# Start-up of the attention FM kernel: when the embedding table is loaded, which engine joins it with the linear weights, and where the constants are built

A Trainium2 kernel in raw Bass, reviewed for correctness before it was run.

## The reference

~~~python
import numpy as np
import jax
import jax.numpy as jnp
def _softmax(x, axis=-1):
    return jax.nn.softmax(x, axis=axis)
def _gelu(x):
    return jax.nn.gelu(x, approximate=True)
def _silu(x):
    return jax.nn.silu(x)
def _sigmoid(x):
    return jax.nn.sigmoid(x)
def _layernorm(x, axis=-1, eps=1e-05):
    m = jnp.mean(x, axis=axis, keepdims=True)
    v = jnp.var(x, axis=axis, keepdims=True)
    return (x - m) / jnp.sqrt(v + eps)
def _scatter_add(tgt, idx, src, axis=0):
    return tgt.at[idx].add(src)
def _segment_sum(src, seg, n):
    return jax.ops.segment_sum(src, seg, n)
kernel_name = 'mk_rec_standalone_d1_rec_r8_4e0ca1'
def setup_inputs(seed: int=0):
    np.random.seed(seed)
    _w = jnp.asarray
    def _rec_inputs():
        import jax
        import jax.numpy as jnp
        _rk = jax.random.key(seed)
        r_x = jnp.stack([jax.random.randint(jax.random.fold_in(jax.random.fold_in(_rk, 1), 0), (2048,), 72, 99964, jnp.int32), jax.random.randint(jax.random.fold_in(jax.random.fold_in(_rk, 1), 1), (2048,), 78, 99917, jnp.int32), jax.random.randint(jax.random.fold_in(jax.random.fold_in(_rk, 1), 2), (2048,), 131, 99898, jnp.int32), jax.random.randint(jax.random.fold_in(jax.random.fold_in(_rk, 1), 3), (2048,), 78, 99862, jnp.int32), jax.random.randint(jax.random.fold_in(jax.random.fold_in(_rk, 1), 4), (2048,), 17, 99945, jnp.int32), jax.random.randint(jax.random.fold_in(jax.random.fold_in(_rk, 1), 5), (2048,), 152, 99949, jnp.int32), jax.random.randint(jax.random.fold_in(jax.random.fold_in(_rk, 1), 6), (2048,), 81, 99775, jnp.int32), jax.random.randint(jax.random.fold_in(jax.random.fold_in(_rk, 1), 7), (2048,), 79, 99885, jnp.int32), jax.random.randint(jax.random.fold_in(jax.random.fold_in(_rk, 1), 8), (2048,), 71, 99987, jnp.int32), jax.random.randint(jax.random.fold_in(jax.random.fold_in(_rk, 1), 9), (2048,), 29, 99954, jnp.int32), jax.random.randint(jax.random.fold_in(jax.random.fold_in(_rk, 1), 10), (2048,), 28, 99945, jnp.int32), jax.random.randint(jax.random.fold_in(jax.random.fold_in(_rk, 1), 11), (2048,), 55, 99939, jnp.int32), jax.random.randint(jax.random.fold_in(jax.random.fold_in(_rk, 1), 12), (2048,), 18, 99907, jnp.int32), jax.random.randint(jax.random.fold_in(jax.random.fold_in(_rk, 1), 13), (2048,), 3, 99946, jnp.int32), jax.random.randint(jax.random.fold_in(jax.random.fold_in(_rk, 1), 14), (2048,), 6, 99946, jnp.int32), jax.random.randint(jax.random.fold_in(jax.random.fold_in(_rk, 1), 15), (2048,), 190, 99935, jnp.int32), jax.random.randint(jax.random.fold_in(jax.random.fold_in(_rk, 1), 16), (2048,), 96, 99865, jnp.int32), jax.random.randint(jax.random.fold_in(jax.random.fold_in(_rk, 1), 17), (2048,), 20, 99964, jnp.int32), jax.random.randint(jax.random.fold_in(jax.random.fold_in(_rk, 1), 18), (2048,), 45, 99917, jnp.int32), jax.random.randint(jax.random.fold_in(jax.random.fold_in(_rk, 1), 19), (2048,), 32, 99942, jnp.int32), jax.random.randint(jax.random.fold_in(jax.random.fold_in(_rk, 1), 20), (2048,), 1, 99938, jnp.int32), jax.random.randint(jax.random.fold_in(jax.random.fold_in(_rk, 1), 21), (2048,), 5, 99978, jnp.int32), jax.random.randint(jax.random.fold_in(jax.random.fold_in(_rk, 1), 22), (2048,), 1, 12483, jnp.int32), jax.random.randint(jax.random.fold_in(jax.random.fold_in(_rk, 1), 23), (2048,), 131, 99973, jnp.int32), jax.random.randint(jax.random.fold_in(jax.random.fold_in(_rk, 1), 24), (2048,), 46, 99986, jnp.int32), jax.random.randint(jax.random.fold_in(jax.random.fold_in(_rk, 1), 25), (2048,), 11, 12488, jnp.int32), jax.random.randint(jax.random.fold_in(jax.random.fold_in(_rk, 1), 26), (2048,), 22, 99973, jnp.int32), jax.random.randint(jax.random.fold_in(jax.random.fold_in(_rk, 1), 27), (2048,), 33, 99714, jnp.int32), jax.random.randint(jax.random.fold_in(jax.random.fold_in(_rk, 1), 28), (2048,), 39, 99987, jnp.int32), jax.random.randint(jax.random.fold_in(jax.random.fold_in(_rk, 1), 29), (2048,), 97, 99990, jnp.int32), jax.random.randint(jax.random.fold_in(jax.random.fold_in(_rk, 1), 30), (2048,), 15, 99971, jnp.int32), jax.random.randint(jax.random.fold_in(jax.random.fold_in(_rk, 1), 31), (2048,), 14, 99990, jnp.int32)], axis=0)
        return r_x
    r_x = _rec_inputs()
    def _L0_rec_setup():
        import jax, jax.numpy as jnp
        import numpy as np
        F = 32
        B = 256
        K = 64
        H = 64
        VOCAB = 12500
        key = jax.random.key(seed)
        ks = jax.random.split(key, 7)
        x = jax.random.randint(ks[0], (F, B), 0, VOCAB)
        emb_v = jax.random.normal(ks[1], (VOCAB, K), jnp.float32) * 0.05
        at_w = jax.random.normal(ks[2], (K, H), jnp.float32) * 0.1
        at_b = jnp.zeros((H,), jnp.float32)
        at_h = jax.random.normal(ks[3], (H, 1), jnp.float32) * 0.1
        p = jax.random.normal(ks[4], (K, 1), jnp.float32) * 0.1
        w0 = jnp.zeros((), jnp.float32)
        w1 = jax.random.normal(ks[5], (VOCAB, 1), jnp.float32) * 0.05
        return {'x': x, 'emb_v': emb_v, 'at_w': at_w, 'at_b': at_b, 'at_h': at_h, 'p': p, 'w0': w0, 'w1': w1}
    _L0_rec_all = _L0_rec_setup()
    _L0_rec_in = {k: v for k, v in _L0_rec_all.items() if k in ('emb_v', 'at_w', 'at_b', 'at_h', 'p', 'w0', 'w1')}
    del _L0_rec_all
    return {'r_x': r_x, 'L0_rec_emb_v': _L0_rec_in['emb_v'], 'L0_rec_at_w': _L0_rec_in['at_w'], 'L0_rec_at_b': _L0_rec_in['at_b'], 'L0_rec_at_h': _L0_rec_in['at_h'], 'L0_rec_p': _L0_rec_in['p'], 'L0_rec_w0': _L0_rec_in['w0'], 'L0_rec_w1': _L0_rec_in['w1']}
def reference(r_x, L0_rec_emb_v, L0_rec_at_w, L0_rec_at_b, L0_rec_at_h, L0_rec_p, L0_rec_w0, L0_rec_w1):
    import jax
    import jax.numpy as jnp
    def _L0_rec_ref(x, emb_v, at_w, at_b, at_h, p, w0, w1):
        import jax, jax.numpy as jnp
        import numpy as np
        F = 32
        B = 256
        K = 64
        H = 64
        VOCAB = 12500
        V = emb_v[x]
        iu, ju = np.triu_indices(F, k=1)
        VV = V[iu] * V[ju]
        hid = jax.nn.relu(jnp.einsum('pbk,kh->pbh', VV, at_w) + at_b)
        score = jnp.einsum('pbh,ho->pbo', hid, at_h)
        pooled = jnp.sum(VV * score, axis=0)
        at_fm_score = pooled @ p
        fm1 = w0 + jnp.sum(w1[x], axis=0)
        logit = at_fm_score + fm1
        prob = jax.nn.sigmoid(logit)
        return prob
    y = _L0_rec_ref(r_x, L0_rec_emb_v, L0_rec_at_w, L0_rec_at_b, L0_rec_at_h, L0_rec_p, L0_rec_w0, L0_rec_w1)
    return y
_drawn_inputs = setup_inputs
def setup_inputs(seed=0):
    import zlib
    import numpy as np
    out = dict(_drawn_inputs(seed))
    spreads = {'L0_rec_at_b': (0.0, 0.8)}
    factors = {'L0_rec_emb_v': 5.784,
     'L0_rec_at_w': 8.0,
     'L0_rec_at_h': 8.0,
     'L0_rec_p': 7.795,
     'L0_rec_w1': 7.883}
    for name, (base, spread) in spreads.items():
        noise = np.random.default_rng([zlib.crc32(name.encode()), seed]).standard_normal(out[name].shape)
        drawn = base * np.exp(spread * noise) if base else spread * noise
        out[name] = jnp.asarray(drawn.astype(out[name].dtype))
    for name, factor in factors.items():
        out[name] = (out[name] * factor).astype(out[name].dtype)
    return out
~~~

## The kernel before

This version passed the check below.

~~~python
import itertools
from contextlib import ExitStack
import concourse.bass as bass
from concourse import mybir
FIELDS, BATCH, EMB, HID, VOCAB = 32, 2048, 64, 64, 12500
QUARTERS = 4
NB = BATCH // QUARTERS
NM = NB // QUARTERS
FILL_M = 4
FILLS = NM // FILL_M
GROUP = FILL_M * QUARTERS
TILES = 2 * FILL_M
GATHERS = 2 * TILES
STEPS = FIELDS // 4
ROUNDS = 2 * STEPS
COLS = GROUP * FIELDS
ORDER = [(s, g) for s in range(STEPS) for g in range(2)]
FIRST_ORDER = [(s, g) for g in range(2) for s in range(STEPS // 2)] + ORDER[ROUNDS // 2:]
TURN_BEFORE = 8
SCORED_AFTER = {3: (-1, (6, 7)), 7: (0, (0, 1)), 11: (0, (2, 3)), 15: (0, (4, 5))}
LAST_STEPS = (6, 7)
X_SLOTS, H_SLOTS, Z_SLOTS = 4, 4, 3
ROW = EMB + 1
EMB_AT, W1_AT = (1, 0), (0, EMB)
JOINT = EMB + 2
RUN = VOCAB // 128 // 4 * 4
PIECES = 4
PIECE = RUN // PIECES
MAIN = 128 * RUN
TAIL_RUN = 4
TAIL = (VOCAB - MAIN) // TAIL_RUN
GROUP_AFTER = (0, 3, 7, 10)
PLAIN_FILLS = 2
W1_SPREAD = range(4, 4 + 2 * QUARTERS * FILL_M // 2)
def segments(s):
    n = FIELDS - 1 - 2 * s
    return [(s, FIELDS - n, n, 0), (STEPS * 2 - 1 - s, n, FIELDS - n, GROUP * n)]
def z_slot(r):
    return (r if r < TURN_BEFORE else r + 1) % Z_SLOTS
TURN_SLOT = TURN_BEFORE % Z_SLOTS
def z_before(r):
    if r == 2:
        return -3
    if r < 2:
        return r - 2
    return r - 2 if TURN_BEFORE <= r < TURN_BEFORE + 2 else r - 3
def afm_kernel(nc, r_x, emb_v, at_w, at_b, at_h, p, w0, w1, out):
    fp32, bf16 = mybir.dt.float32, mybir.dt.bfloat16
    int32, uint32 = mybir.dt.int32, mybir.dt.uint32
    ALU = mybir.AluOpType
    ACT = mybir.ActivationFunctionType
    AX = mybir.AxisListType
    table = nc.dram_tensor("table", (VOCAB, JOINT), fp32, kind="Internal").ap()
    ctx = ExitStack()
    with ctx:
        def sb(name, shape, dt=fp32):
            return ctx.enter_context(nc.sbuf_tensor(name, shape, dt))
        def ps(name, shape):
            return ctx.enter_context(nc.psum_tensor(name, shape, fp32))
        def sem(name):
            return ctx.enter_context(nc.semaphore(name))
        w_sb = sb("w_sb", [128, HID])
        bias = sb("bias", [128, 1])
        hcol = sb("hcol", [128, 1])
        pcol = sb("pcol", [128, 1])
        pmask = sb("pmask", [128, 2])
        w0_sb = sb("w0_sb", [QUARTERS, 1])
        ident = sb("ident", [128, 128])
        score_w = sb("score_w", [128, FIELDS // 2, FIELDS])
        zeros = sb("zeros", [128, COLS], bf16)
        upper = sb("upper", [128, FIELDS])
        jrow_i = sb("jrow_i", [128, FIELDS], int32)
        prow_i = sb("prow_i", [128, 1], int32)
        bits_i = sb("bits_i", [128, 4], int32)
        row_i = sb("row_i", [128, 1])
        row_q = sb("row_q", [128, 1])
        pick_Q = sb("pick_Q", [128, QUARTERS])
        pick = sb("pick", [128, 2 * QUARTERS - 1])
        idx_raw = sb("idx_raw", [128, NB], int32)
        idx = sb("idx", [128, NB], uint32)
        joint_idx = sb("joint_idx", [128, NB], uint32)
        raw = sb("raw", [128, RUN, EMB])
        raw_w1 = sb("raw_w1", [128, RUN])
        joined = sb("joined", [128, RUN, JOINT])
        tail = sb("tail", [TAIL, TAIL_RUN, JOINT])
        tail_w1 = sb("tail_w1", [TAIL, TAIL_RUN])
        rows = [sb(f"rows{i}", [128, TILES, 2, ROW]) for i in range(2)]
        V = [sb(f"V{i}", [128, 2 * GROUP, FIELDS]) for i in range(2)]
        pV = sb("pV", [128, 2 * GROUP, 2, 2, FIELDS // 2])
        X = sb("X", [128, X_SLOTS, 2, 2 * COLS])
        H = sb("H", [128, H_SLOTS, 2, 2 * COLS])
        gram = [sb(f"gram{i}", [128, GROUP, FIELDS]) for i in range(2)]
        prod = sb("prod", [128, GROUP, FIELDS])
        idx_wrap, idx_sum = [z[:, :, :].rearrange("p b j -> p (b j)") for z in (gram[0], prod)]
        part = sb("part", [128, FILLS * GROUP])
        w1_all = sb("w1_all", [128, QUARTERS, NM])
        y_sb = sb("y_sb", [QUARTERS, QUARTERS, NM])
        warm = sb("warm", [QUARTERS, 1])
        Z = ps("Z", [128, Z_SLOTS, 2, COLS])
        SG = [ps(f"SG{i}", [128, GROUP, FIELDS]) for i in range(2)]
        logit = Z[0:QUARTERS, 0:2, :, 0:NM].rearrange("a s h m -> a (s h) m")
        idx_loaded = sem("idx_loaded")
        idx_chain = sem("idx_chain")
        idx_ready = sem("idx_ready")
        w1_loaded = sem("w1_loaded")
        raw_loaded = [sem(f"raw_loaded{k}") for k in range(PIECES)]
        rows_joined = [sem(f"rows_joined{k}") for k in range(PIECES)]
        tail_loaded = sem("tail_loaded")
        w1_joined = sem("w1_joined")
        table_stored = sem("table_stored")
        w_loaded = sem("w_loaded")
        h_loaded = sem("h_loaded")
        p_loaded = sem("p_loaded")
        bias_loaded = sem("bias_loaded")
        w0_loaded = sem("w0_loaded")
        zeros_ready = sem("zeros_ready")
        iotas_ready = sem("iotas_ready")
        mask_chain = sem("mask_chain")
        consts_ready = sem("consts_ready")
        pmask_ready = sem("pmask_ready")
        score_w_cleared = sem("score_w_cleared")
        ident_cleared = sem("ident_cleared")
        ident_ready = sem("ident_ready")
        w1_first = sem("w1_first")
        first_rows = [sem(f"first_rows{g}") for g in range(2)]
        first_turned = sem("first_turned")
        first_v = sem("first_v")
        second_rows = sem("second_rows")
        rows_gathered = [sem(f"rows_gathered{i}") for i in range(2)]
        rows_turned = sem("rows_turned")
        w1_kept = sem("w1_kept")
        v_ready = sem("v_ready")
        pv_ready = sem("pv_ready")
        x_ready = sem("x_ready")
        z_ready = sem("z_ready")
        hid_ready = sem("hid_ready")
        scored = sem("scored")
        gram_ready = sem("gram_ready")
        gram_masked = sem("gram_masked")
        prod_ready = sem("prod_ready")
        part_ready = sem("part_ready")
        sigmoid_loaded = sem("sigmoid_loaded")
        logit_ready = sem("logit_ready")
        y_ready = sem("y_ready")
        y_stored = sem("y_stored")
        block = ctx.enter_context(nc.Block())
        def over_fills(eng, fill):
            fill(0, 0, True, False)
            with eng.Fori(1, FILLS - 2, 2) as t:
                fill(t, 1, False, False)
                fill(t + 1, 0, False, False)
            fill(FILLS - 1, (FILLS - 1) % 2, False, True)
        def gathered(t, parity):
            return 16 * GATHERS // 2 * (t - parity)
        def piece(dram, k):
            return dram[0:MAIN, :].rearrange("(p r) k -> p r k", p=128)[:, k * PIECE:(k + 1) * PIECE, :]
        def last_rows(dram):
            return dram[MAIN:VOCAB, :].rearrange("(p r) k -> p r k", r=TAIL_RUN)
        def load_idx(eng, q):
            eng.dma_start(idx_raw[q * FIELDS:(q + 1) * FIELDS, :], r_x[:, q * NB:(q + 1) * NB]).then_inc(idx_loaded, 16)
        def load_piece(eng, k):
            eng.dma_start(raw[:, k * PIECE:(k + 1) * PIECE, :], piece(emb_v, k)).then_inc(raw_loaded[k], 16)
        def store_piece(eng, k):
            eng.dma_start(piece(table, k), joined[:, k * PIECE:(k + 1) * PIECE, :]).then_inc(table_stored, 16)
        @block.sync
        def _(sp):
            for q in range(QUARTERS // 2):
                load_idx(sp, q)
            for k in range(PIECES):
                load_piece(sp, k)
            sp.dma_start(tail[:, :, 1:1 + EMB], last_rows(emb_v)).then_inc(tail_loaded, 16)
            sp.wait_ge(first_rows[0], 16 * GATHERS // 2)
            sp.wait_ge(w1_joined, 4)
            for k in range(PIECES):
                sp.wait_ge(rows_joined[k], 1)
                store_piece(sp, k)
            sp.wait_ge(tail_loaded, 16)
            sp.dma_start(last_rows(table), tail[:, :, :]).then_inc(table_stored, 16)
            sp.wait_ge(y_ready, 1)
            sp.dma_start(out.rearrange("(q a m) o -> a q (m o)", q=QUARTERS, a=QUARTERS), y_sb[:, :, :]).then_inc(y_stored, 16)
            sp.wait_ge(y_stored, 16)
        @block.gpsimd
        def _(pool):
            nc.gpsimd.iota(prow_i[:, :], pattern=[[0, 1]], base=0, channel_multiplier=1)
            nc.gpsimd.iota(jrow_i[:, :], pattern=[[1, FIELDS]], base=0, channel_multiplier=0).then_inc(iotas_ready, 1)
            nc.gpsimd.memset(ident[:, :], 0.0).then_inc(ident_cleared, 1)
            pool.wait_ge(ident_cleared, 1)
            nc.gpsimd.affine_select(out=ident[:, :], in_=ident[:, :], compare_op=ALU.not_equal, fill=1.0, base=0,
                                    pattern=[[-1, 128]], channel_multiplier=1).then_inc(ident_ready, 1)
            flat = table.rearrange("v (k o) -> (v k) o", o=1)
            def gather(t, paced=False):
                joint = t >= PLAIN_FILLS
                source, at_rows = (flat, joint_idx) if joint else (emb_v, idx)
                for g in range(2):
                    for m in range(FILL_M):
                        if paced and g == 0 and m == 0:
                            pool.wait_ge(scored, STEPS * (t - 3) + LAST_STEPS[0] - 1)
                        elif paced and m % 2 == 0:
                            pool.wait_ge(z_ready, ROUNDS * (t - 2) + GROUP_AFTER[2 * g + m // 2])
                        for half in range(2):
                            col = (2 * half + g) * NM + t * FILL_M + m
                            c0, c1 = (0, ROW) if joint else (EMB_AT[half], EMB_AT[half] + EMB)
                            arrived = first_rows[g] if t == 0 else second_rows if t == 1 else rows_gathered[t % 2]
                            pool.indirect_dma_start(out=rows[t % 2][:, g * FILL_M + m, half, c0:c1], out_offset=None,
                                                    in_=source,
                                                    in_offset=bass.IndirectOffsetOnAxis(ap=at_rows[:, col:col + 1], axis=0)
                                                    ).then_inc(arrived, 16)
            plain_w1 = [(Q, n) for n in range(PLAIN_FILLS * FILL_M) for Q in range(QUARTERS)]
            def gather_w1(Q, n):
                at = bass.IndirectOffsetOnAxis(ap=idx[:, Q * NM + n:Q * NM + n + 1], axis=0)
                pool.indirect_dma_start(out=w1_all[:, Q, n:n + 1], out_offset=None, in_=w1, in_offset=at
                                        ).then_inc(w1_first, 16)
            pool.wait_ge(idx_ready, 1)
            gather(0)
            pool.wait_ge(idx_ready, 2)
            gather(1)
            pool.wait_ge(idx_ready, 4)
            pool.wait_ge(table_stored, 16 * (PIECES + 1))
            pool.wait_ge(first_turned, 2)
            gather(2)
            pool.wait_ge(rows_turned, 1)
            gather(3)
            for t in range(4, FILLS):
                pool.wait_ge(rows_turned, t - 2)
                pool.wait_ge(w1_kept, 2 * (t - 1 - PLAIN_FILLS))
                gather(t, paced=True)
                if t in W1_SPREAD:
                    gather_w1(*plain_w1[W1_SPREAD.index(t)])
            for Q, n in plain_w1[len(W1_SPREAD):]:
                gather_w1(Q, n)
        @block.vector
        def _(dve):
            nc.vector.memset(zeros[:, :], 0.0).then_inc(zeros_ready, 1)
            dve.wait_ge(idx_loaded, 16 * QUARTERS)
            for k, (m0, m1) in enumerate(((0, FILL_M), (FILL_M, NM))):
                raws, wrap, total, ok = [z[:, :].rearrange("p (a m) -> p a m", a=QUARTERS)[:, :, m0:m1]
                                         for z in (idx_raw, idx_wrap, idx_sum, idx)]
                nc.vector.tensor_scalar(wrap, raws, 0.0, float(VOCAB), ALU.is_lt, ALU.mult).then_inc(idx_chain, 1)
                dve.wait_ge(idx_chain, 2 * k + 1)
                nc.vector.tensor_tensor(total, raws, wrap, ALU.add).then_inc(idx_chain, 1)
                dve.wait_ge(idx_chain, 2 * k + 2)
                nc.vector.tensor_scalar(ok, total, 0.0, float(VOCAB - 1), ALU.max, ALU.min).then_inc(idx_ready, 1)
            dve.wait_ge(idx_ready, 2)
            for half in range(2):
                cols = slice(half * 2 * NM, (half + 1) * 2 * NM)
                nc.vector.tensor_scalar(joint_idx[:, cols], idx[:, cols], float(JOINT), float(half), ALU.mult, ALU.add
                                        ).then_inc(idx_ready, 1)
            dve.wait_ge(w1_loaded, 32)
            for c in (0, 1 + EMB):
                nc.vector.tensor_copy(joined[:, :, c], raw_w1[:, :]).then_inc(w1_joined, 1)
                nc.vector.tensor_copy(tail[:, :, c], tail_w1[:, :]).then_inc(w1_joined, 1)
            for k in range(PIECES // 2):
                dve.wait_ge(raw_loaded[k], 16)
                r0, r1 = k * PIECE, (k + 1) * PIECE
                nc.vector.tensor_copy(joined[:, r0:r1, 1:1 + EMB], raw[:, r0:r1, :]).then_inc(rows_joined[k], 1)
            nc.vector.memset(score_w[:, :, :], 0.0).then_inc(score_w_cleared, 1)
            nc.vector.memset(pick[:, :], 0.0).then_inc(mask_chain, 1)
            dve.wait_ge(iotas_ready, 1)
            dve.wait_ge(mask_chain, 1)
            nc.vector.memset(pick[:, QUARTERS - 1:QUARTERS], 1.0)
            nc.vector.tensor_scalar(bits_i[:, 0:1], prow_i[:, :], 15, 1, ALU.bitwise_and, ALU.logical_shift_left)
            nc.vector.tensor_scalar(bits_i[:, 1:2], prow_i[:, :], 4, 1, ALU.logical_shift_right, ALU.bitwise_and)
            nc.vector.tensor_scalar(bits_i[:, 2:3], prow_i[:, :], 4, 2, ALU.logical_shift_right, ALU.bitwise_and)
            nc.vector.tensor_scalar(bits_i[:, 3:4], prow_i[:, :], 6, None, ALU.logical_shift_right).then_inc(mask_chain, 1)
            dve.wait_ge(mask_chain, 2)
            nc.vector.tensor_tensor(row_i[:, :], bits_i[:, 0:1], bits_i[:, 1:2], ALU.add)
            nc.vector.tensor_tensor(row_q[:, :], bits_i[:, 2:3], bits_i[:, 3:4], ALU.add).then_inc(mask_chain, 1)
            dve.wait_ge(mask_chain, 3)
            nc.vector.tensor_scalar(upper[:, :], jrow_i[:, :], row_i[:, :], None, ALU.is_gt)
            nc.vector.tensor_scalar(pick_Q[:, :], jrow_i[:, 0:QUARTERS], row_q[:, :], None, ALU.is_equal).then_inc(mask_chain, 1)
            nc.vector.memset(pmask[:, :], 0.0).then_inc(mask_chain, 1)
            def from_columns():
                dve.wait_ge(mask_chain, 5)
                dve.wait_ge(p_loaded, 32)
                for half in range(2):
                    rng = slice(64 * half, 64 * half + 64)
                    last = nc.vector.tensor_copy(pmask[rng, half:half + 1], pcol[rng, :])
                last.then_inc(pmask_ready, 1)
                dve.wait_ge(score_w_cleared, 1)
                dve.wait_ge(h_loaded, 32)
                for half in range(2):
                    rng = slice(64 * half, 64 * half + 64)
                    for slot in range(FIELDS // 2):
                        c = half * (FIELDS // 2) + slot
                        last = nc.vector.tensor_copy(score_w[rng, slot, c:c + 1], hcol[rng, :])
                last.then_inc(consts_ready, 1)
            def mask_gram(t, parity):
                dve.wait_ge(gram_ready, t + 1)
                shape = [128, GROUP, FIELDS - 1]
                nc.vector.tensor_tensor(gram[parity][:, :, 1:FIELDS], SG[parity][:, :, 1:FIELDS],
                                        upper[:, 1:FIELDS].unsqueeze(1).to_broadcast(shape), ALU.mult
                                        ).then_inc(gram_masked, 1)
            def weigh(t, parity):
                dve.wait_ge(gram_masked, t + 1)
                dve.wait_ge(scored, STEPS * (t + 1))
                nc.vector.tensor_tensor(prod[:, :, 1:FIELDS], SG[parity][:, :, 1:FIELDS], gram[parity][:, :, 1:FIELDS],
                                        ALU.mult).then_inc(prod_ready, 1)
            def sum_pairs(t):
                dve.wait_ge(prod_ready, t + 1)
                nc.vector.tensor_reduce(part[:, bass.ds(t * GROUP, GROUP)], prod[:, :, 1:FIELDS], AX.X, ALU.add
                                        ).then_inc(part_ready, 1)
            def products(t, parity, first, last):
                if not first:
                    dve.wait_ge(v_ready, t)
                for r, (s, g) in enumerate(FIRST_ORDER if first else ORDER):
                    if first and r == STEPS // 2:
                        from_columns()
                    if first and r in (0, STEPS // 2):
                        dve.wait_ge(first_v, g + 1)
                    if r == 8:
                        mask_gram(t, parity)
                    if r == 10 and not first:
                        weigh(t - 1, 1 - parity)
                    if r == 12 and not first:
                        sum_pairs(t - 1)
                    if not first:
                        dve.wait_ge(z_ready, ROUNDS * t + r - 2 * X_SLOTS + 1)
                    elif s >= X_SLOTS:
                        dve.wait_ge(z_ready, FIRST_ORDER.index((s - X_SLOTS, g)) + 1)
                    for slot, j0, nj, c0 in segments(s):
                        shape = [128, 2, GROUP, nj]
                        b0, x0 = g * GROUP, g * COLS + c0
                        vj = V[parity][:, b0:b0 + GROUP, j0:FIELDS].unsqueeze(1).to_broadcast(shape)
                        vi = V[parity][:, b0:b0 + GROUP, 2 * slot:2 * slot + 2].rearrange("p b c -> p c b")
                        xo = X[:, s % X_SLOTS, :, x0:x0 + GROUP * nj].rearrange("p c (b j) -> p c b j", j=nj)
                        last_one = nc.vector.tensor_tensor(xo, vj, vi.unsqueeze(3).to_broadcast(shape), ALU.mult)
                    last_one.then_inc(x_ready, 1)
            over_fills(dve, products)
            weigh(FILLS - 1, (FILLS - 1) % 2)
            sum_pairs(FILLS - 1)
        @block.scalar
        def _(act):
            def keep_v(t, parity):
                act.wait_ge(rows_turned, t)
                if not (isinstance(t, int) and t == 1):
                    act.wait_ge(x_ready, ROUNDS * (t - 1))
                    act.wait_ge(gram_ready, t - 1)
                nc.scalar.copy(V[parity][:, :, :], Z[:, TURN_SLOT, :, :].rearrange("p g (b f) -> p (g b) f", f=FIELDS)
                               ).then_inc(v_ready, 1)
            def keep_pv(t, parity, half):
                if isinstance(t, int) and t == 0:
                    act.wait_ge(first_v, 2)
                    act.wait_ge(pmask_ready, 1)
                else:
                    act.wait_ge(v_ready, t)
                    act.wait_ge(gram_ready, t)
                nc.scalar.activation(pV[:, :, half, :, :], V[parity][:, :, :].rearrange("p b (i c) -> p b c i", c=2),
                                     ACT.Copy, scale=pmask[:, half:half + 1]).then_inc(pv_ready, 1)
            def keep_w1(t, parity):
                for half in range(2):
                    src = rows[parity][:, :, half, W1_AT[half]].rearrange("p (g m) -> p g m", g=2)
                    nc.scalar.copy(w1_all[:, 2 * half:2 * half + 2, bass.ds(t * FILL_M, FILL_M)], src
                                   ).then_inc(w1_kept, 1)
            for q in range(QUARTERS // 2, QUARTERS):
                load_idx(nc.scalar, q)
            nc.scalar.dma_start(raw_w1[:, :], w1[0:MAIN, :].rearrange("(p r) o -> p (r o)", p=128)).then_inc(w1_loaded, 16)
            for half in range(2):
                lo, hi = half * 64, half * 64 + 64
                nc.scalar.dma_start(w_sb[lo:hi, :], at_w).then_inc(w_loaded, 16)
            for half in range(2):
                lo, hi = half * 64, half * 64 + 64
                nc.scalar.dma_start(bias[lo:hi, :], at_b.rearrange("(h o) -> h o", o=1)).then_inc(bias_loaded, 16)
                nc.scalar.dma_start(pcol[lo:hi, :], p).then_inc(p_loaded, 16)
                nc.scalar.dma_start(hcol[lo:hi, :], at_h).then_inc(h_loaded, 16)
            nc.scalar.dma_start(tail_w1[:, :], w1[MAIN:VOCAB, :].rearrange("(p r) o -> p (r o)", r=TAIL_RUN)).then_inc(w1_loaded, 16)
            nc.scalar.dma_start(w0_sb[:, :], w0.to_broadcast([QUARTERS, 1])).then_inc(w0_loaded, 16)
            for k in range(PIECES // 2, PIECES):
                act.wait_ge(raw_loaded[k], 16)
                r0, r1 = k * PIECE, (k + 1) * PIECE
                nc.scalar.copy(joined[:, r0:r1, 1:1 + EMB], raw[:, r0:r1, :]).then_inc(rows_joined[k], 1)
            act.wait_ge(ident_ready, 1)
            nc.scalar.activation(warm[:, :], ident[0:QUARTERS, 0:1], ACT.Sigmoid).then_inc(sigmoid_loaded, 1)
            def first_keep_v(g):
                act.wait_ge(first_turned, g + 1)
                nc.scalar.copy(V[0][:, g * GROUP:(g + 1) * GROUP, :], SG[1][:, :, :]).then_inc(first_v, 1)
            first_keep_v(0)
            act.wait_ge(bias_loaded, 32)
            def relus(t, parity, first, last):
                for r in range(ROUNDS):
                    if not last and not first:
                        if r == 8:
                            keep_v(t + 1, 1 - parity)
                        if r == 10:
                            keep_pv(t + 1, 1 - parity, 0)
                        if r == 12:
                            keep_w1(t + 1, 1 - parity)
                        if r == 14:
                            keep_pv(t + 1, 1 - parity, 1)
                    if first and r == STEPS // 2:
                        first_keep_v(1)
                        for half in range(2):
                            keep_pv(0, 0, half)
                    act.wait_ge(z_ready, ROUNDS * t + r + 1)
                    s, g = (FIRST_ORDER if first else ORDER)[r]
                    if g == 0 and (not first or s >= H_SLOTS):
                        act.wait_ge(scored, STEPS * t + s - H_SLOTS + 1)
                    nc.scalar.activation(H[:, s % H_SLOTS, :, COLS * g:COLS * g + COLS], Z[:, z_slot(r), :, :], ACT.Relu,
                                         bias=bias[:, 0:1]).then_inc(hid_ready, 1)
                if first:
                    keep_v(1, 1)
                    for half in range(2):
                        keep_pv(1, 1, half)
            over_fills(act, relus)
            act.wait_ge(w0_loaded, 16)
            act.wait_ge(logit_ready, 1)
            nc.scalar.activation(y_sb[:, :, :], logit,
                                 ACT.Sigmoid, bias=w0_sb[:, 0:1]).then_inc(y_ready, 1)
        @block.tensor
        def _(pe):
            def turn(t, parity):
                if isinstance(t, int) and t == 1:
                    pe.wait_ge(second_rows, 16 * GATHERS)
                else:
                    pe.wait_ge(rows_gathered[parity], gathered(t, parity))
                embs = rows[parity][:, :, :, :].rearrange("p t h k -> p t (h k)")
                for g in range(2):
                    for m in range(FILL_M):
                        last = nc.tensor.transpose(Z[:, TURN_SLOT, g, 128 * m:128 * m + 128],
                                                   embs[:, g * FILL_M + m, 1:1 + 2 * EMB], ident[:, :])
                last.then_inc(rows_turned, 1)
            def first_turn(g):
                pe.wait_ge(first_rows[g], 16 * GATHERS // 2)
                if g == 1:
                    pe.wait_ge(first_v, 1)
                embs = rows[0][:, :, :, :].rearrange("p t h k -> p t (h k)")
                banked = SG[1][:, :, :].rearrange("p b f -> p (b f)")
                for m in range(FILL_M):
                    last = nc.tensor.transpose(banked[:, 128 * m:128 * m + 128],
                                               embs[:, g * FILL_M + m, 1:1 + 2 * EMB], ident[:, :])
                last.then_inc(first_turned, 1)
            def keep_busy(n):
                for _ in range(n):
                    nc.tensor.matmul(SG[0][0:32, :, :], zeros[:, 0:32], zeros[:, :].rearrange("p (b j) -> p b j", j=FIELDS),
                                     start=True, stop=True)
            def hidden(t, r, first, last):
                pe.wait_ge(x_ready, ROUNDS * t + r + 1)
                if r == TURN_BEFORE + 2 and not first and not last:
                    pe.wait_ge(v_ready, t + 1)
                elif not first or r >= Z_SLOTS:
                    pe.wait_ge(hid_ready, ROUNDS * t + z_before(r) + 1)
                pe.nop(nofuse=True)
                s, g = (FIRST_ORDER if first else ORDER)[r]
                for half in range(2):
                    k = slice(64 * half, 64 * half + 64)
                    for par in range(2):
                        done = nc.tensor.matmul(Z[64 * par:64 * par + 64, z_slot(r), half, :], w_sb[k, :],
                                                X[k, s % X_SLOTS, par, COLS * g:COLS * g + COLS], start=True, stop=True)
                done.then_inc(z_ready, 1)
            def scores(t, parity, s):
                order = FIRST_ORDER if isinstance(t, int) and t == 0 else ORDER
                pe.wait_ge(hid_ready, ROUNDS * t + order.index((s, 1)) + 1)
                if s == 0:
                    if isinstance(t, int) and t == 0:
                        pe.wait_ge(consts_ready, 1)
                    pe.wait_ge(gram_masked, t + 1)
                for slot, j0, nj, c0 in segments(s):
                    for g in range(2):
                        for half in range(2):
                            at = 32 * (2 * g + half)
                            hid = H[:, s % H_SLOTS, half, g * COLS + c0:g * COLS + c0 + GROUP * nj]
                            last = nc.tensor.matmul(SG[parity][at:at + 32, :, j0:FIELDS], score_w[:, slot, :],
                                                    hid.rearrange("p (b j) -> p b j", j=nj),
                                                    start=(s == 0 and c0 == 0), stop=(s == STEPS - 1 and c0 > 0),
                                                    skip_group_check=True)
                last.then_inc(scored, 1)
            def grams(t, parity):
                pe.wait_ge(pv_ready, 2 * t + 2)
                if not (isinstance(t, int) and t <= 1):
                    pe.wait_ge(prod_ready, t - 1)
                for b in range(GROUP):
                    for g in range(2):
                        for half in range(2):
                            at = 32 * (2 * g + half)
                            last = nc.tensor.matmul(SG[parity][at:at + 32, b, :],
                                                    pV[:, g * GROUP + b, half, :, :].rearrange("p c i -> p (c i)"),
                                                    V[parity][:, g * GROUP + b, :], start=(b == 0), stop=(b == GROUP - 1),
                                                    skip_group_check=True)
                last.then_inc(gram_ready, 1)
            pe.wait_ge(ident_ready, 1)
            first_turn(0)
            pe.wait_ge(zeros_ready, 1)
            keep_busy(6)
            pe.wait_ge(w_loaded, 32)
            def products(t, parity, first, last):
                for r in range(ROUNDS):
                    if r == TURN_BEFORE and not first and not last:
                        pe.wait_ge(hid_ready, ROUNDS * t + TURN_BEFORE - Z_SLOTS + 1)
                        turn(t + 1, 1 - parity)
                    hidden(t, r, first, last)
                    if first and r == 3:
                        first_turn(1)
                    if first and r == 5:
                        grams(0, 0)
                    if first and r == ROUNDS - 1:
                        pe.wait_ge(hid_ready, ROUNDS - 2)
                        turn(1, 1)
                    if r in SCORED_AFTER:
                        back, steps = SCORED_AFTER[r]
                        for s in steps:
                            if back == 0:
                                scores(t, parity, s)
                            elif not first:
                                scores(t - 1, 1 - parity, s)
                    if r == ROUNDS - 1 and not last:
                        grams(t + 1, 1 - parity)
            def linear_term():
                pe.wait_ge(w1_first, 16 * QUARTERS * PLAIN_FILLS * FILL_M)
                pe.wait_ge(w1_kept, 2 * (FILLS - PLAIN_FILLS))
                pe.wait_ge(hid_ready, ROUNDS * FILLS)
                for Q in range(QUARTERS):
                    for q in range(QUARTERS):
                        rng = slice(32 * q, 32 * q + 32)
                        nc.tensor.matmul(logit[:, q, :], pick[rng, QUARTERS - 1 - Q:2 * QUARTERS - 1 - Q],
                                         w1_all[rng, Q, :], start=(Q == 0), stop=False,
                                         tile_position=(32 * q, 0), skip_group_check=True)
            over_fills(pe, products)
            for s in LAST_STEPS:
                scores(FILLS - 1, (FILLS - 1) % 2, s)
            linear_term()
            by_q = part[:, :].rearrange("p (m q) -> p q m", q=QUARTERS)
            for done, m0, m1 in ((FILLS - 1, 0, NM - FILL_M), (FILLS, NM - FILL_M, NM)):
                pe.wait_ge(part_ready, done)
                for q in range(QUARTERS):
                    last = nc.tensor.matmul(logit[:, q, m0:m1], pick_Q[:, :], by_q[:, q, m0:m1],
                                            start=False, stop=True, skip_group_check=True)
            last.then_inc(logit_ready, 1)
_INS = ["r_x", "L0_rec_emb_v", "L0_rec_at_w", "L0_rec_at_b", "L0_rec_at_h", "L0_rec_p", "L0_rec_w0", "L0_rec_w1"]
def kernel(**inputs):
    import numpy as _np
    import concourse.bacc as _bacc
    from concourse import mybir as _mybir
    from concourse.bass_utils import run_bass_kernel_spmd as _run
    nc = _bacc.Bacc("TRN2", target_bir_lowering=False, num_devices=1)
    arrays, args = {}, []
    for name in _INS:
        a = _np.ascontiguousarray(inputs[name])
        if a.ndim == 0:
            a = a.reshape(1, 1)
        arrays[f"in_{name}_dram"] = a
        args.append(nc.dram_tensor(f"in_{name}_dram", a.shape, _mybir.dt.from_np(a.dtype), kind="ExternalInput").ap())
    out = nc.dram_tensor("out_dram", (BATCH, 1), _mybir.dt.float32, kind="ExternalOutput").ap()
    afm_kernel(nc, *args, out)
    r = _run(nc, [arrays], core_ids=[0])
    return r.results[0]["out_dram"]
~~~

## The change

The change reorders start-up so that the first gathers, which feed the first products, do not compete with the bulk load of the embedding table. The sync engine holds its table loads until part of the first group has been gathered. All four joining copies move to the vector engine between the first and second halves of the first fill's early rounds, which frees the scalar engine for the first evacuation. The small mask and weight constants are built earlier, while the vector engine waits for gathered rows.

~~~diff
--- before.py
+++ after.py
@@ -165,12 +165,12 @@
         @block.sync
         def _(sp):
             for q in range(QUARTERS // 2):
                 load_idx(sp, q)
+            sp.wait_ge(first_rows[0], 16 * GATHERS // 4)
             for k in range(PIECES):
                 load_piece(sp, k)
             sp.dma_start(tail[:, :, 1:1 + EMB], last_rows(emb_v)).then_inc(tail_loaded, 16)
-            sp.wait_ge(first_rows[0], 16 * GATHERS // 2)
             sp.wait_ge(w1_joined, 4)
             for k in range(PIECES):
                 sp.wait_ge(rows_joined[k], 1)
                 store_piece(sp, k)
@@ -248,12 +248,8 @@
             dve.wait_ge(w1_loaded, 32)
             for c in (0, 1 + EMB):
                 nc.vector.tensor_copy(joined[:, :, c], raw_w1[:, :]).then_inc(w1_joined, 1)
                 nc.vector.tensor_copy(tail[:, :, c], tail_w1[:, :]).then_inc(w1_joined, 1)
-            for k in range(PIECES // 2):
-                dve.wait_ge(raw_loaded[k], 16)
-                r0, r1 = k * PIECE, (k + 1) * PIECE
-                nc.vector.tensor_copy(joined[:, r0:r1, 1:1 + EMB], raw[:, r0:r1, :]).then_inc(rows_joined[k], 1)
             nc.vector.memset(score_w[:, :, :], 0.0).then_inc(score_w_cleared, 1)
             nc.vector.memset(pick[:, :], 0.0).then_inc(mask_chain, 1)
             dve.wait_ge(iotas_ready, 1)
             dve.wait_ge(mask_chain, 1)
@@ -268,23 +264,27 @@
             dve.wait_ge(mask_chain, 3)
             nc.vector.tensor_scalar(upper[:, :], jrow_i[:, :], row_i[:, :], None, ALU.is_gt)
             nc.vector.tensor_scalar(pick_Q[:, :], jrow_i[:, 0:QUARTERS], row_q[:, :], None, ALU.is_equal).then_inc(mask_chain, 1)
             nc.vector.memset(pmask[:, :], 0.0).then_inc(mask_chain, 1)
-            def from_columns():
-                dve.wait_ge(mask_chain, 5)
-                dve.wait_ge(p_loaded, 32)
-                for half in range(2):
-                    rng = slice(64 * half, 64 * half + 64)
-                    last = nc.vector.tensor_copy(pmask[rng, half:half + 1], pcol[rng, :])
-                last.then_inc(pmask_ready, 1)
-                dve.wait_ge(score_w_cleared, 1)
-                dve.wait_ge(h_loaded, 32)
-                for half in range(2):
-                    rng = slice(64 * half, 64 * half + 64)
-                    for slot in range(FIELDS // 2):
-                        c = half * (FIELDS // 2) + slot
-                        last = nc.vector.tensor_copy(score_w[rng, slot, c:c + 1], hcol[rng, :])
-                last.then_inc(consts_ready, 1)
+            dve.wait_ge(mask_chain, 5)
+            dve.wait_ge(p_loaded, 32)
+            for half in range(2):
+                rng = slice(64 * half, 64 * half + 64)
+                last = nc.vector.tensor_copy(pmask[rng, half:half + 1], pcol[rng, :])
+            last.then_inc(pmask_ready, 1)
+            dve.wait_ge(score_w_cleared, 1)
+            dve.wait_ge(h_loaded, 32)
+            for half in range(2):
+                rng = slice(64 * half, 64 * half + 64)
+                for slot in range(FIELDS // 2):
+                    c = half * (FIELDS // 2) + slot
+                    last = nc.vector.tensor_copy(score_w[rng, slot, c:c + 1], hcol[rng, :])
+            last.then_inc(consts_ready, 1)
+            def join():
+                for k in range(PIECES):
+                    dve.wait_ge(raw_loaded[k], 16)
+                    r0, r1 = k * PIECE, (k + 1) * PIECE
+                    nc.vector.tensor_copy(joined[:, r0:r1, 1:1 + EMB], raw[:, r0:r1, :]).then_inc(rows_joined[k], 1)
             def mask_gram(t, parity):
                 dve.wait_ge(gram_ready, t + 1)
                 shape = [128, GROUP, FIELDS - 1]
                 nc.vector.tensor_tensor(gram[parity][:, :, 1:FIELDS], SG[parity][:, :, 1:FIELDS],
@@ -303,9 +303,9 @@
                 if not first:
                     dve.wait_ge(v_ready, t)
                 for r, (s, g) in enumerate(FIRST_ORDER if first else ORDER):
                     if first and r == STEPS // 2:
-                        from_columns()
+                        join()
                     if first and r in (0, STEPS // 2):
                         dve.wait_ge(first_v, g + 1)
                     if r == 8:
                         mask_gram(t, parity)
@@ -363,12 +363,8 @@
                 nc.scalar.dma_start(pcol[lo:hi, :], p).then_inc(p_loaded, 16)
                 nc.scalar.dma_start(hcol[lo:hi, :], at_h).then_inc(h_loaded, 16)
             nc.scalar.dma_start(tail_w1[:, :], w1[MAIN:VOCAB, :].rearrange("(p r) o -> p (r o)", r=TAIL_RUN)).then_inc(w1_loaded, 16)
             nc.scalar.dma_start(w0_sb[:, :], w0.to_broadcast([QUARTERS, 1])).then_inc(w0_loaded, 16)
-            for k in range(PIECES // 2, PIECES):
-                act.wait_ge(raw_loaded[k], 16)
-                r0, r1 = k * PIECE, (k + 1) * PIECE
-                nc.scalar.copy(joined[:, r0:r1, 1:1 + EMB], raw[:, r0:r1, :]).then_inc(rows_joined[k], 1)
             act.wait_ge(ident_ready, 1)
             nc.scalar.activation(warm[:, :], ident[0:QUARTERS, 0:1], ACT.Sigmoid).then_inc(sigmoid_loaded, 1)
             def first_keep_v(g):
                 act.wait_ge(first_turned, g + 1)
~~~

## The check

The check is the build for the chip, then a run in the instruction-level simulator with its race detector on. The run must end, and the outputs must be finite and agree with the reference within bounds. The ways it can end:

A. it passes
B. a data race: two accesses to the same memory (SBUF, PSUM or DRAM) that nothing orders, a PSUM bank conflict among them
C. a semaphore race: a wait that different increments can meet, or an increment or clear that is not ordered with a wait and can change what the wait sees
D. deadlock or hang: instructions wait on each other for ever, whether the build finds the cycle, the simulator stops, or the run times out
E. NaN or inf turns up in an output or on the way
F. wrong values: finite, but they differ from the reference by more than the check allows
G. a read of memory that was never written or still holds another tile's data, or an access out of bounds
H. the build refuses the kernel: no space, an operand or instruction that the hardware rules do not allow, or a check of the builder such as low-precision accumulation
I. the chip stops the program with an error

## The review, before the run

**New wait on the gathers.** This place deserves the least trust: `sp.wait_ge(first_rows[0], 16 * GATHERS // 4)`.
- With `TILES = 8` and `GATHERS = 16`, the threshold is 64.
- `gather(0)` issues `FILL_M * 2 = 8` indirect DMAs on `first_rows[0]`, each with `.then_inc(arrived, 16)`, for a total of 128.
- Pool issues all eight with no wait between them, so all can be in flight together. Nothing orders their completions.
- The value 64 can come from any four of the eight, or from partial progress of more than four. The Trainium skill (DMA: Bandwidth & Descriptors) says DMAs are not ordered by sharing an engine or queue. It also says an intermediate value of a semaphore shared by DMAs in flight does not tell what has landed.
- No data depends on this wait: `load_piece` reads `emb_v` and writes `raw`, neither touched by the gathers' destinations. The values stay right, but a detector that asks which increments satisfy a wait has an ambiguous case.

**Other DMA waits, for comparison.**
- Full counts: `idx_loaded` 64 of 64, `w1_loaded` 32 of 32, `table_stored` 80 of 80, `second_rows` 256 of 256, `w1_first` 512 of 512.
- `raw_loaded[k]` has one semaphore per piece, and `first_rows[g]` one per group.
- `rows_gathered[parity]` is reused, but each new batch waits on `rows_turned`. For t=4 Pool needs `rows_turned >= 2`, which follows the turn that consumed 256.
- The removed line waited for 128 of 128. The new wait is the only partial DMA count in the kernel. Partial counts such as those on `z_ready` and `hid_ready` come from one in-order engine each.

**`raw` and `joined`.** SP writes `raw`, and DVE reads each piece after `dve.wait_ge(raw_loaded[k], 16)`. All writers of `joined` are now on DVE. SP stores after `w1_joined >= 4` (two copies for each of two columns) and `rows_joined[k] >= 1`. Columns 0, 1:65 and 65 cover all 66, and `4 * PIECE = 96 = RUN`, so nothing unwritten is stored. Safe.

**`table`.** Five stores raise `table_stored` to 80, and Pool waits for 80 before `gather(2)`. Dropping the old full wait before the stores loses no data ordering, because the plain gathers read `emb_v`. `tail` still waits for `tail_loaded` and `w1_joined`. Safe.

**Deadlock.** SP needs gathers from `gather(0)`, which needs `idx_ready >= 1`. That needs the four index loads, two of which SP issues before its new wait. `join()` runs at r=4, after DVE has signalled the four x products that `hidden` rounds 0 to 3 use, so `first_turn(1)` does not depend on the join. ACT no longer waits on `raw_loaded`. No cycle.

**Constants.** `mask_chain` gets exactly five DVE increments before `dve.wait_ge(mask_chain, 5)`. The `pmask` and `score_w` copies follow their memsets through `mask_chain` and `score_w_cleared`. `p_loaded` and `h_loaded` wait for 32 of 32. ACT reads `pmask` after `pmask_ready`, PE reads `score_w` after `consts_ready`. `upper` is covered by the in-order wait on 5. Safe.

**Loops.** `join()` runs only under the Python condition `first and r == STEPS // 2`, so once. Loop semaphore counts are unchanged.

**PSUM, shapes and numerics.** Banks, matmul flags and operands are unchanged. The join is the same fp32 copy on another engine. The moved copies keep their partition ranges. No new SBUF allocation.

Only the ambiguous wait stays open. It would pass only if the detector takes one queue's completions as ordered, and the kernel's otherwise consistent full-count waits and split semaphores speak against relying on that.

Chances: A 24%, B 3%, C 67%, D 2%, E 0.5%, F 1%, G 1%, H 1%, I 0.5%.

Forecast: C.

## The result

The version failed with a semaphore race.

~~~text
SemaphoreRace: SP (I-55) waits for semaphore $129 first_rows0 >= 64, which can be met by Pool (I-86) (incremented it to 16), Pool (I-89) (incremented it to 32), Pool (I-92) (incremented it to 48), Pool (I-95) (incremented it to 64) and also by Pool (I-98) (incremented it to 80), Pool (I-101) (incremented it to 96), Pool (I-104) (incremented it to 112), Pool (I-107) (incremented it to 128): on hardware the wait may pass after either.
~~~

## The repair

A later version passed the same check. Against the failing version:

~~~diff
--- before.py
+++ after.py
@@ -96,6 +96,7 @@
         w1_all = sb("w1_all", [128, QUARTERS, NM])
         y_sb = sb("y_sb", [QUARTERS, QUARTERS, NM])
         warm = sb("warm", [QUARTERS, 1])
+        asked = sb("asked", [QUARTERS, 1])
         Z = ps("Z", [128, Z_SLOTS, 2, COLS])
         SG = [ps(f"SG{i}", [128, GROUP, FIELDS]) for i in range(2)]
         logit = Z[0:QUARTERS, 0:2, :, 0:NM].rearrange("a s h m -> a (s h) m")
@@ -114,6 +115,7 @@
         bias_loaded = sem("bias_loaded")
         w0_loaded = sem("w0_loaded")
         zeros_ready = sem("zeros_ready")
+        first_asked = sem("first_asked")
         iotas_ready = sem("iotas_ready")
         mask_chain = sem("mask_chain")
         consts_ready = sem("consts_ready")
@@ -166,7 +168,7 @@
         def _(sp):
             for q in range(QUARTERS // 2):
                 load_idx(sp, q)
-            sp.wait_ge(first_rows[0], 16 * GATHERS // 4)
+            sp.wait_ge(first_asked, 1)
             for k in range(PIECES):
                 load_piece(sp, k)
             sp.dma_start(tail[:, :, 1:1 + EMB], last_rows(emb_v)).then_inc(tail_loaded, 16)
@@ -205,6 +207,8 @@
                                                     in_=source,
                                                     in_offset=bass.IndirectOffsetOnAxis(ap=at_rows[:, col:col + 1], axis=0)
                                                     ).then_inc(arrived, 16)
+                        if t == 0 and g == 0 and m == FILL_M - 2:
+                            nc.gpsimd.memset(asked[:, :], 0.0).then_inc(first_asked, 1)
             plain_w1 = [(Q, n) for n in range(PLAIN_FILLS * FILL_M) for Q in range(QUARTERS)]
             def gather_w1(Q, n):
                 at = bass.IndirectOffsetOnAxis(ap=idx[:, Q * NM + n:Q * NM + n + 1], axis=0)
~~~

## Which parts matter

Each of these was run through the same check:

- only the part of the repair at lines 99 to 99 (from `Z = ps("Z", [128, Z_SLOTS, 2, COLS])`) of the failing version: failed with a semaphore race, as before
- only the part of the repair at lines 117 to 117 (from `iotas_ready = sem("iotas_ready")`) of the failing version: failed with a semaphore race, as before
- the repair without its part at lines 169 to 169 (from `sp.wait_ge(first_rows[0], 16 * GATHERS // 4)`) of the failing version: failed with a semaphore race, as before
- the repair without its part at lines 208 to 208 (from `plain_w1 = [(Q, n) for n in range(PLAIN_FILLS * FILL_M) for Q in range`) of the failing version: deadlocked ("DeadlockException: Deadlock detected! / simulate(): machine quiescent with 21 timeline(s) still parked — deadlock: /   core 0 I-183: parked on SemWait { wait: SyncWait { sync_type: semaphore, id: 114, ant_name: Some("table_stored"), wait_mode: sem_ge_imm, wait_value: Some(80), wait_reg: None }, receive_overhead_ns: 8 }")

## Why

**The fault.** The change put `sp.wait_ge(first_rows[0], 16 * GATHERS // 4)` before the table loads. `GATHERS` is 2 × 8 = 16, so the wait asks for 64.

For `t == 0` and `g == 0`, `gather` runs four values of `m` and two values of `half`. That makes eight indirect DMAs on `first_rows[0]`, each with `.then_inc(arrived, 16)`, for a total of 128. The only waits in `gather` depend on `paced`, which is false in `gather(0)`, so all eight can be in flight together.

Half of the total therefore picks out no particular four gathers. The tool lists exactly these eight Pool increments. I-86, I-89, I-92 and I-95 raise the count to 64 in issue order. I-98, I-101, I-104 and I-107 raise it on to 128. If any of the later four completes early, it can fill the count in place of one of the first four, and the detector refuses such a wait.

The version before waited on the same semaphore for `16 * GATHERS // 2`, which is 128. All eight increments are needed to reach that value, so nothing could stand in for anything else, and that version passed.

**What removes it.** The repair changes SP's wait to `sp.wait_ge(first_asked, 1)`. It also adds a Pool instruction after the gathers of `m == FILL_M - 2`, namely `nc.gpsimd.memset(asked[:, :], 0.0).then_inc(first_asked, 1)`. At that point in code order `m` has been 0, 1 and 2, so six of the eight gathers have been issued. `first_asked` has one increment in the whole kernel and one wait, for 1, so only one increment can meet it.

The runs of parts decide between the lines.
- With everything except the new wait, the old race returns. Replacing the partial count is necessary.
- With everything except the `memset`, the kernel deadlocks. SP then stands at `first_asked`, which nothing raises, ahead of its `load_piece` calls and its stores in code order. Pool comes later to `pool.wait_ge(table_stored, 16 * (PIECES + 1))`, and it is the waiter that the tool quotes, parked on `table_stored` at 80. Pool waits for SP's stores, and SP waits for an increment that no line makes.
- The declarations of `asked` and `first_asked` alone each leave the race. They supply the tile and the semaphore that the two working lines use. Omitting one of them was not run.

The rest of the change has nothing to do with the fault: `join()` on the vector engine, the constants built earlier, and the copies removed from the scalar engine. The repair leaves all of it as it was, and the version passes.

**Cure or silence.** The ambiguous wait is gone, so this is a cure of the race. It also changes the meaning: SP no longer waits until some rows have landed, but until Pool has passed the point of asking for six gathers. That suffices, because no data hung on the old wait. `load_piece` reads `emb_v` and writes `raw`, which the gathers do not write.

**What is not settled.** No timing is shown, so it is open how well either wait keeps the table loads out of the gathers' way. Waiting at the new place for the full 128 would also leave only one meaning, at the price of a later start (not run). So would a separate semaphore for the first four gathers, with PE waiting for both (not run).

## On a chip

By the code, this wait would not spoil values on a chip, since it decides when SP begins the loads from `emb_v` into `raw` and `tail` and what follows them on SP, and the users of those loads wait on `raw_loaded[k]` and `tail_loaded`. What would vary is the start time: the Trainium skill (DMA: Bandwidth & Descriptors) says that DMAs in flight on one semaphore can fill each other's counts. No chip run is shown.

## The review in hindsight

The forecast of C was right, and it named the line. The deciding step was to count the increments against the threshold: "The value 64 can come from any four of the eight, or from partial progress of more than four." The tool's message gives the same arithmetic, with four Pool increments up to 64 and four more up to 128.

It also helped to compare the new wait with the removed one ("The removed line waited for 128 of 128") and to keep two questions apart. One is whether data depends on the wait, and the answer was no. The other is whether the wait has one meaning, and again the answer was no. A review that stopped at the first question would have passed the kernel.

The chance left for a pass rested on the detector perhaps treating one queue's completions as ordered. The result shows that it does not. The clearances of the join, the constants and the table stores fit the repair, which leaves them alone and passes. No real flaw in the argument shows.

## What to carry to other kernels

When a change lowers a wait threshold on a DMA semaphore, add up every increment that can reach it before the wait passes, those already landed and those still in flight. If the threshold is below that total and nothing orders the transfers among themselves, the wait names no particular transfer; here the detector refused it even though the wait was for pacing and no data depended on it. Where data depends on the wait, wait for the full count. For pacing, a semaphore with a single increment of its own leaves one meaning, but an increment made after the transfers are issued, as in this repair, does not show that any data has landed. When a wait moves to a new semaphore, add the incrementing line with it, for without it this kernel deadlocked.
